# Start-up of the first batch: per-set query loads, weight and key splits moved between engines, and a new plan for the first attention set

A Trainium2 kernel in raw Bass, reviewed for correctness before it was run.

## The reference

~~~python
import numpy as np
import jax
import jax.numpy as jnp
def _softmax(x, axis=-1):
    return jax.nn.softmax(x, axis=axis)
def _gelu(x):
    return jax.nn.gelu(x, approximate=True)
def _silu(x):
    return jax.nn.silu(x)
def _sigmoid(x):
    return jax.nn.sigmoid(x)
def _layernorm(x, axis=-1, eps=1e-05):
    m = jnp.mean(x, axis=axis, keepdims=True)
    v = jnp.var(x, axis=axis, keepdims=True)
    return (x - m) / jnp.sqrt(v + eps)
def _scatter_add(tgt, idx, src, axis=0):
    return tgt.at[idx].add(src)
def _segment_sum(src, seg, n):
    return jax.ops.segment_sum(src, seg, n)
kernel_name = 'mk_seq_preln_d1_jaxref_r8_3b5cac'
def setup_inputs(seed: int=0):
    np.random.seed(seed)
    _w = jnp.asarray
    def _L0_attn_setup():
        import jax, jax.numpy as jnp
        import numpy as np
        B, T, C, H = (2, 256, 128, 16)
        D = C // H
        def _alibi_slopes(n_heads):
            return 2.0 ** (-(8.0 / n_heads) * jnp.arange(1, n_heads + 1, dtype=jnp.float32))
        key = jax.random.key(seed)
        k1, k2, k3 = jax.random.split(key, 3)
        return {'x': jax.random.normal(k1, (B, T, C), dtype=jnp.float32), 'w_attn': jax.random.normal(k2, (C, 3 * C), dtype=jnp.float32) * 0.02, 'b_attn': jnp.zeros((3 * C,), dtype=jnp.float32), 'w_proj': jax.random.normal(k3, (C, C), dtype=jnp.float32) * 0.02, 'b_proj': jnp.zeros((C,), dtype=jnp.float32)}
    _L0_attn_in = _L0_attn_setup()
    def _L0_ffn_setup():
        import jax, jax.numpy as jnp
        import numpy as np
        TEMPERATURE = 0.5
        CAPACITY_FACTOR = 1.25
        TOP_K = 1
        key = jax.random.key(seed)
        ks = jax.random.split(key, 5)
        B, S, D, H, E = (4, 256, 128, 256, 8)
        s = 0.02
        return {'x': jax.random.normal(ks[0], (B, S, D), jnp.float32), 'gate_w': jax.random.normal(ks[1], (E, D), jnp.float32) * s, 'gate_b': jnp.zeros((E,), jnp.float32), 'rms_w': jnp.ones((E,), jnp.float32), 'w1': jax.random.normal(ks[2], (E, D, H), jnp.float32) * s, 'b1': jnp.zeros((E, H), jnp.float32), 'w2': jax.random.normal(ks[3], (E, H, D), jnp.float32) * s, 'b2': jnp.zeros((E, D), jnp.float32)}
    _L0_ffn_in = _L0_ffn_setup()
    _d = {'L0_attn_x': _L0_attn_in['x'], 'L0_attn_w_attn': _L0_attn_in['w_attn'], 'L0_attn_b_attn': _L0_attn_in['b_attn'], 'L0_attn_w_proj': _L0_attn_in['w_proj'], 'L0_attn_b_proj': _L0_attn_in['b_proj'], 'L0_ffn_gate_w': _L0_ffn_in['gate_w'], 'L0_ffn_gate_b': _L0_ffn_in['gate_b'], 'L0_ffn_rms_w': _L0_ffn_in['rms_w'], 'L0_ffn_w1': _L0_ffn_in['w1'], 'L0_ffn_b1': _L0_ffn_in['b1'], 'L0_ffn_w2': _L0_ffn_in['w2'], 'L0_ffn_b2': _L0_ffn_in['b2']}
    _x0 = _d['L0_attn_x']
    _d['L0_attn_x'] = jax.random.normal(jax.random.fold_in(jax.random.key(seed), 1), (4, 512, 128), dtype=_x0.dtype)
    del _x0
    return _d
def reference(L0_attn_x, L0_attn_w_attn, L0_attn_b_attn, L0_attn_w_proj, L0_attn_b_proj, L0_ffn_gate_w, L0_ffn_gate_b, L0_ffn_rms_w, L0_ffn_w1, L0_ffn_b1, L0_ffn_w2, L0_ffn_b2):
    def _L0_attn_ref(x, w_attn, b_attn, w_proj, b_proj):
        import jax, jax.numpy as jnp
        import numpy as np
        B, T, C, H = (2, 256, 128, 16)
        D = C // H
        def _alibi_slopes(n_heads):
            return 2.0 ** (-(8.0 / n_heads) * jnp.arange(1, n_heads + 1, dtype=jnp.float32))
        b, t, c = x.shape
        qkv = (x @ w_attn + b_attn).reshape(b, t, 3, H, D).transpose(2, 0, 3, 1, 4)
        q, k, v = (qkv[0], qkv[1], qkv[2])
        scores = jnp.einsum('bhtd,bhsd->bhts', q, k) / jnp.sqrt(jnp.float32(D))
        slopes = _alibi_slopes(H)
        pos = jnp.arange(t, dtype=scores.dtype)
        scores = scores + slopes[None, :, None, None] * pos[None, None, None, :]
        causal = jnp.tril(jnp.ones((t, t), dtype=bool))
        scores = jnp.where(causal[None, None], scores, -jnp.inf)
        attn = jax.nn.softmax(scores, axis=-1)
        y = jnp.einsum('bhts,bhsd->bhtd', attn, v)
        y = y.transpose(0, 2, 1, 3).reshape(b, t, c)
        return y @ w_proj + b_proj
    def _L0_ffn_ref(x, gate_w, gate_b, rms_w, w1, b1, w2, b2):
        import jax, jax.numpy as jnp
        import numpy as np
        TEMPERATURE = 0.5
        CAPACITY_FACTOR = 1.25
        TOP_K = 1
        B, S, D = x.shape
        E = gate_w.shape[0]
        xf = x.reshape(-1, D)
        N = xf.shape[0]
        logits = xf @ gate_w.T + gate_b
        eps = jnp.finfo(logits.dtype).eps
        ms = jnp.mean(logits * logits, axis=-1, keepdims=True)
        logits = logits * jax.lax.rsqrt(ms + eps) * rms_w
        gates = jax.nn.softmax(logits / TEMPERATURE, axis=-1)
        g, idx = jax.lax.top_k(gates, TOP_K)
        g, idx = (g[:, 0], idx[:, 0])
        capacity = min(int(np.ceil(N * TOP_K / E * CAPACITY_FACTOR)), N)
        counts = jnp.zeros((E,), jnp.int32).at[idx].add(1)
        active = (counts > 0) & (capacity >= 1)
        mask = active[idx].astype(gates.dtype)
        masked = g * mask
        norm_g = masked / (masked + 1e-06)
        h = jax.nn.gelu(jnp.einsum('nd,edh->neh', xf, w1) + b1, approximate=False)
        y = jnp.einsum('neh,ehd->ned', h, w2) + b2
        out = (y * norm_g[:, None, None]).sum(axis=1)
        return out.reshape(B, S, D)
    x = L0_attn_x
    x = x + _L0_attn_ref(_layernorm(x, axis=-1), L0_attn_w_attn, L0_attn_b_attn, L0_attn_w_proj, L0_attn_b_proj)
    x = x + _L0_ffn_ref(_layernorm(x, axis=-1), L0_ffn_gate_w, L0_ffn_gate_b, L0_ffn_rms_w, L0_ffn_w1, L0_ffn_b1, L0_ffn_w2, L0_ffn_b2)
    return x
_drawn_inputs = setup_inputs
def setup_inputs(seed=0):
    import zlib
    import numpy as np
    out = dict(_drawn_inputs(seed))
    spreads = {'L0_attn_b_attn': (0.0, 0.392),
     'L0_attn_b_proj': (0.0, 0.1),
     'L0_ffn_gate_b': (0.0, 0.8),
     'L0_ffn_rms_w': (1.0, 0.6),
     'L0_ffn_b1': (0.0, 0.1),
     'L0_ffn_b2': (0.0, 0.1)}
    factors = {'L0_attn_w_attn': 4.022, 'L0_ffn_gate_w': 8.0}
    for name, (base, spread) in spreads.items():
        noise = np.random.default_rng([zlib.crc32(name.encode()), seed]).standard_normal(out[name].shape)
        drawn = base * np.exp(spread * noise) if base else spread * noise
        out[name] = jnp.asarray(drawn.astype(out[name].dtype))
    for name, factor in factors.items():
        out[name] = (out[name] * factor).astype(out[name].dtype)
    return out
~~~

## The kernel before

This version passed the check below.

Parts that the change does not touch are left out, as marked.

~~~python
from contextlib import ExitStack
from concourse import mybir
ALU = mybir.AluOpType
ACT = mybir.ActivationFunctionType
AX = mybir.AxisListType
F32 = mybir.dt.float32
F32R = mybir.dt.float32r
BF16 = mybir.dt.bfloat16
I32 = mybir.dt.int32
P = 128
QUADS = 4
QR = P // QUADS
TERMS = 3
MASKED = -3.0e38
MASKED_SCORE = -1.0e30
EPS_LN = 1e-5
EPS_F32 = 1.1920929e-07
EPS_GATE = 1e-6
RSQRT_GUESS = 0x5F3759DF
V_BANKS, A_BANKS = 3, 3
KINDS = 3
ROW_D, ROW_Q, CONST_TERM = 16, 4, 3
ALIBI_D, MAX_D = 4, 6
MAX_ROWS = MAX_D * ROW_D + CONST_TERM
C_IDENT, C_MASK, C_KEY, C_QUERY, C_QUAD = 0, 128, 640, 1152, 1156
PLACES = 16
EARLY_PLAN = {
    "max": (-1, 0, 2, 3, 4, 5, 6, 8, 9, 9, 11), "take_max": (12,),
    "exp": (4, 4, 5, 6, 8, 8, 9, 11, 11, 13, 14, 14), "pv": (11, 15), "pv_last": (0,),
}
LATER_PLAN = {
    "max": (-1, -1, 2, 3, 4, 5, 6, 7, 9, 10, 11), "take_max": (13,),
    "exp": (4, 5, 6, 7, 8, 9, 10, 10, 12, 13, 14, 15), "pv": (12, 15), "pv_last": (0,),
}
STAGES = {
    "y_low": (2, 14, 0), "y_high": (0, 4, 1), "y_norm": (0, 5, 1), "attention": (0, 7, 1),
    "z_norm": (0, 13, 1), "z": (0, 15, 1), "logits": (2, 4, 1), "route": (2, 13, 1), "gates": (3, 13, 1),
    "ffn": (1, 14, 2), "x_stats": (0, 15, -1), "x_norm": (1, 7, -1), "x": (1, 10, -1), "k": (1, 12, -1),
    "q": (1, 15, -1), "v": (1, 14, -1), "b2": (2, 15, 0),
}
SCALAR_STAGES = {
    "k_high": (1, 7, -1), "q_high": (1, 11, -1), "gates": (3, 1, 1),
}
TILES = (5, 1, 5, 5)
LAST_TILES = (2, 2, 4)
FFN1_AT = (1, 1, 2, 2, 4)
FFN2_AT = (4, 7, 9, 11, 14)
FFN_TAIL_AT, LOGITS_TAIL_AT = 4, 8
# ... lines 49 to 52 left out
def block_kernel(nc, x, w_attn, w_proj, w1, w2, columns, rows, consts, out):
    B, T, C = x.shape
    H = 16
    D = C // H
    NT = w2.shape[1]
    E = (columns.shape[1] - NT - 2) // 2
    TB = T // P
    SETS = H // QUADS
    UNITS = KINDS * QUADS
    HB = 6
    Q_LOADS = 16 * TERMS
    K_LOADS = 16 * 2
    K_LOW_LOADS = 16
    assert C == P and T == 512 and D == 8 and NT == 16
    MAX_UNITS = [(3, (0,)), (2, (0,)), (3, (1,)), (2, (1,)), (1, (0, 1)), (3, (2,)), (2, (2,)),
                 (3, (3,)), (2, (3,)), (1, (2, 3)), (0, (0, 1, 2, 3))]
    KEY_BLOCKS = [[0], [1, 3], [2]]
    KIND_AT = [0, 512, 1024]
    PCOLS = 1280
    with ExitStack() as ctx:
        def sb(name, shape, dt=F32):
            return ctx.enter_context(nc.sbuf_tensor(name, shape, dt))
        def bank(name):
            return ctx.enter_context(nc.psum_tensor(name, [P, 512], F32))
        def sem(name):
            return ctx.enter_context(nc.semaphore(name))
# ... lines 79 to 160 left out
        ident_set = sem("ident_set")
        warm_set = sem("warm_set")
        wa_loaded = sem("wa_loaded")
        rows_loaded = sem("rows_loaded")
        wp_loaded = sem("wp_loaded")
        w1_loaded = sem("w1_loaded")
        w2_loaded = sem("w2_loaded")
        xres_loaded = sem("xres_loaded")
        q_loaded = sem("q_loaded")
        k_loaded = [[sem(f"k_loaded{half}{q}") for q in range(QUADS)] for half in range(2)]
        k_low_loaded = [[sem(f"k_low_loaded{half}{q}") for q in range(QUADS)] for half in range(2)]
        m_loaded = sem("m_loaded")
        stored = sem("stored")
        wa_split = sem("wa_split")
        w1_split = sem("w1_split")
        w2_split = sem("w2_split")
        hidden_split = sem("hidden_split")
        v_const = sem("v_const")
        zeros_set = sem("zeros_set")
        mask_ready = sem("mask_ready")
        q_const = sem("q_const")
        k_const = sem("k_const")
        v_filled = sem("v_filled")
        v_freed = sem("v_freed")
        e_filled = sem("e_filled")
        e_freed = sem("e_freed")
# ... lines 187 to 213 left out
        gate_in = sem("gate_in")
        gate_exp = sem("gate_exp")
        ffn2_done = sem("ffn2_done")
        b2_ready = sem("b2_ready")
        ffn_evacuated = sem("ffn_evacuated")
        result_ready = sem("result_ready")
        x_view = x.rearrange("b (n p) c -> b p n c", p=P)
        out_view = out.rearrange("b (n p) c -> b p n c", p=P)
        def q_count(b):
            return Q_LOADS * b + 16 * max(0, b - 2)
        def next_set(b, s):
            return (b, s + 1) if s < SETS - 1 else (b + 1, 0)
        def plan(n):
            return EARLY_PLAN if n <= SETS else LATER_PLAN
        def planned(b, s, k, what):
            return [unit for unit, place in enumerate(plan(SETS * b + s)[what]) if place == k]
        def maxima_due(n, k):
            units = []
            for ahead in (1, 2):
                for unit, place in enumerate(plan(n + ahead - 1)["max"]):
                    at = place if (n + ahead) % SETS else max(place, 0)
                    if at == k - PLACES * (ahead - 1) and n + ahead < SETS * B:
                        units.append(((n + ahead) // SETS, (n + ahead) % SETS, unit))
            return units
        def chunk(b, s):
            n = SETS * b + s - SETS - 1
            if n < 0:
                return 0, range(0)
            sizes = LAST_TILES if b == B - 1 and s > 0 else TILES
            first = sum(sizes[:n % SETS])
            return n // SETS, range(first, first + sizes[n % SETS])
        def send_k(queue, part, half, g, q, loaded):
            rows = QR * q + half * QR // 2
            queue.dma_start(k_stack[ROW_Q * q + g::ROW_D, 2 * half:2 * half + 2, q, :].bitcast(F32),
                            part[rows:rows + QR // 2, :].bitcast(F32)).then_inc(loaded, 16)
        def inverse_sqrt(engine, settle, y, src, scale, eps, v, t, fused=False):
            settle(engine.tensor_scalar(v, src, scale, eps, ALU.mult, ALU.add))
            settle(engine.tensor_scalar(y.bitcast(I32), v.bitcast(I32), -0.5, float(RSQRT_GUESS), ALU.mult, ALU.add))
            for _ in range(3):
                if fused:
                    settle(engine.scalar_tensor_tensor(out=t, in0=y, scalar=-0.5, in1=y, op0=ALU.mult, op1=ALU.mult))
                    settle(engine.tensor_tensor(t, t, v, ALU.mult))
                    settle(engine.scalar_tensor_tensor(out=y, in0=t, scalar=1.5, in1=y, op0=ALU.add, op1=ALU.mult))
                else:
                    settle(engine.tensor_tensor(t, y, y, ALU.mult))
                    settle(engine.tensor_tensor(t, t, v, ALU.mult))
                    settle(engine.tensor_scalar(t, t, -0.5, 1.5, ALU.mult, ALU.add))
                    settle(engine.tensor_tensor(y, y, t, ALU.mult))
        block = ctx.enter_context(nc.Block())
        @block.sync
        def _(sp):
            def load_x(b):
                if b >= 1:
                    sp.wait_ge(xn_ready, b)
                sp.dma_start(x_in[:], x_view[b]).then_inc(x_loaded, 16)
            def load_residual(b):
                if b >= 1:
                    sp.wait_ge(xb_ready, b)
                sp.dma_start(x_res[:], x_view[b]).then_inc(xres_loaded, 16)
            def load_q(b):
                if b >= 2:
                    sp.wait_ge(e_filled, UNITS * SETS * (b - 1))
                    sp.dma_start(q_stack[b % 2][MAX_ROWS:MAX_ROWS + 2 * ROW_D - CONST_TERM:ROW_Q, :, :].bitcast(F32),
                                 zeros[0:2 * QUADS * SETS, :]).then_inc(q_loaded, 16)
                if b < 2:
                    sp.wait_ge(q_const, SETS * (b + 1))
                for g, part in ((0, 0), (1, 0), (2, 1)):
                    sp.wait_ge(q_split, 2 * b + part + 1)
                    sp.dma_start(q_stack[b % 2][g::ROW_Q, :, :].bitcast(F32),
                                 (q_hi, q_lo)[part][:].bitcast(F32)).then_inc(q_loaded, 16)
            def load_k(b, half, quads=range(QUADS)):
                if b == 0:
                    sp.wait_ge(k_const, QUADS * (half + 1))
                else:
                    sp.wait_ge(e_filled, UNITS * (SETS * (b - 1) + 2 * half + 2))
                sp.wait_ge(k_split, 2 * b + 1)
                for q in quads:
                    for g in (0, 2):
                        send_k(sp, k_hi, half, g, q, k_loaded[half][q])
            def load_max(b, s):
                sp.wait_ge(m_ready, SETS * b + s + 1)
                for r, part in ((MAX_ROWS, m_hi), (MAX_ROWS + ROW_D, m_lo)):
                    sp.dma_start(q_stack[b % 2][r:r + ROW_D - CONST_TERM:ROW_Q, s, :].bitcast(F32),
                                 part[:].bitcast(F32)).then_inc(m_loaded, 16)
            def store(b):
                sp.wait_ge(result_ready, b + 1)
                sp.dma_start(out_view[b], result[:]).then_inc(stored, 16)
            load_x(0)
            sp.dma_start(cst[:, C_KEY:], consts[:, C_KEY:]).then_inc(cst_loaded, 16)
            sp.dma_start(w_attn_sb[:], w_attn).then_inc(wa_loaded, 16)
            sp.dma_start(cst[:, C_MASK:C_KEY], consts[:, C_MASK:C_KEY]).then_inc(mask_loaded, 16)
            sp.dma_start(cols_sb[:], columns).then_inc(rows_loaded, 16)
            sp.dma_start(rows_sb[:], rows.to_broadcast([P, rows.shape[1]])).then_inc(rows_loaded, 16)
            sp.dma_start(w1_sb[:], w1).then_inc(w1_loaded, 16)
            load_k(0, 0, [0])
            load_q(0)
            load_k(0, 0, [3])
            load_k(0, 1)
            sp.dma_start(w_proj_sb[:], w_proj).then_inc(wp_loaded, 16)
            sp.dma_start(w2_sb[:], w2).then_inc(w2_loaded, 16)
            load_residual(0)
            load_x(1)
            load_max(0, 0)
            for b in range(B):
                for s in range(SETS):
                    if s == 0 and b >= 1:
                        load_k(b, 1)
                        load_residual(b)
                        if b + 1 < B:
                            load_x(b + 1)
                    if s == 1 and b >= 2:
                        store(b - 2)
                    if s == 2 and b + 1 < B:
                        load_k(b + 1, 0)
                        load_q(b + 1)
                    if next_set(b, s)[0] < B:
                        load_max(*next_set(b, s))
            store(B - 2)
            store(B - 1)
            sp.wait_ge(stored, 16 * B)
        @block.gpsimd
        def _(pool):
            def split(src, hi, lo, done, step):
                pool.tensor_copy(hi, src).then_inc(done, 1)
                pool.wait_ge(done, step + 1)
                pool.tensor_tensor(lo, src, hi.bitcast(F32), ALU.subtract).then_inc(done, 1)
            def split_low(b, part):
                full, hi, lo, parts, loads, count = (
                    (k_full, k_hi, k_lo, k_split, k_low_loaded[0] + k_low_loaded[1], K_LOW_LOADS * b),
                    (q_full, q_hi, q_lo, q_split, [q_loaded], q_count(b)))[part]
                pool.wait_ge(parts, 2 * b + 1)
                if b >= 1:
                    for loaded in loads:
                        pool.wait_ge(loaded, count)
                pool.tensor_tensor(lo[:], full[:], hi[:].bitcast(F32), ALU.subtract).then_inc(parts, 1)
            def set_ones(tile, e):
                slots = tile[:].rearrange("p n (s e) q i -> p (n s) e q i", e=2)[:, :, e, :, :]
                pool.memset(slots[:, :, :, 16 + 8 * e:24 + 8 * e], 1.0).then_inc(v_const, 1)
            def load_k_low(b, half):
                if b == 0:
                    pool.wait_ge(k_const, QUADS * (half + 1))
                else:
                    pool.wait_ge(e_filled, UNITS * (SETS * (b - 1) + 2 * half + 2))
                pool.wait_ge(k_split, 2 * b + 2)
                for q in range(QUADS):
                    send_k(pool, k_lo, half, 1, q, k_low_loaded[half][q])
# ... lines 360 to 364 left out
            def x_rstd(b):
                pool.wait_ge(x_stats_ready, b + 1)
                inverse_sqrt(pool, settle, rstd1[:], mv1[:, :, 1], 1.0, EPS_LN, var[:, 0, :], var[:, 1, :])
                pool.sem_inc(x_rstd_ready, 1)
            def z_rstd(b):
                pool.wait_ge(z_stats_ready, b + 1)
                inverse_sqrt(pool, settle, rstd2[:], mv2[:, :, 1], 1.0, EPS_LN, var[:, 0, :], var[:, 1, :])
                pool.sem_inc(z_rstd_ready, 1)
            def norm_logits(b):
                pool.wait_ge(square_ready, b + 1)
                inverse_sqrt(pool, settle, inverse_rms[:], mean_square[:], 1.0 / E, EPS_F32, var[:, 0, :], var[:, 1, :])
                settle(pool.tensor_tensor(lg2[:], lg[:], inverse_rms[:].unsqueeze(2).to_broadcast([P, TB, E]), ALU.mult))
                pool.tensor_tensor(lg[:], lg2[:], rms_rows.unsqueeze(1).to_broadcast([P, TB, E]),
                                   ALU.mult).then_inc(logits_normed, 1)
            pool.memset(zeros[:], 0.0).then_inc(zeros_set, 1)
            pool.wait_ge(zeros_set, 1)
            pool.affine_select(out=ident, in_=zeros[:, 0:P], compare_op=ALU.not_equal, fill=1.0, base=0,
                               pattern=[[1, P]], channel_multiplier=-1).then_inc(ident_set, 1)
            pool.affine_select(out=ident_bf[:], in_=zeros[:, 0:P], compare_op=ALU.not_equal, fill=1.0, base=0,
                               pattern=[[1, P]], channel_multiplier=-1).then_inc(mask_ready, 1)
            pool.affine_select(out=score_mask[:], in_=zeros[:, 0:P], compare_op=ALU.is_ge, fill=MASKED_SCORE, base=0,
                               pattern=[[1, P]], channel_multiplier=-1).then_inc(mask_ready, 1)
            pool.wait_ge(wa_loaded, 16)
            split(w_attn_sb[:], w_attn_hi[:], w_attn_lo[:], wa_split, 0)
            pool.wait_ge(xn_ready, 1)
            settle(pool.memset(v_ones[0][:], 0.0))
            for e in range(2):
                set_ones(v_ones[0], e)
            split_low(0, 0)
            load_k_low(0, 0)
            load_k_low(0, 1)
            settle(pool.memset(v_ones[1][:], 0.0))
            for e in range(2):
                set_ones(v_ones[1], e)
            def residual(b):
                pool.wait_ge(xres_loaded, 16 * (b + 1))
                if b >= 1:
                    pool.wait_ge(x2_ready, b)
                pool.tensor_tensor(xb_res[:], x_res[:], b_proj_rows.unsqueeze(1).to_broadcast([P, TB, C]),
                                   ALU.add).then_inc(xb_ready, 1)
            for b in range(B):
                for s in range(SETS):
# ... lines 407 to 409 left out
                    if s == 1 and b + 1 < B:
                        x_rstd(b + 1)
                        split_low(b + 1, 0)
                        split_low(b + 1, 1)
                    if s == 2 and b + 1 < B:
# ... lines 415 to 417 left out
                    if b == 0 and s == 0:
                        pool.wait_ge(w1_loaded, 16)
                        split(w1_sb[:], w1_hi[:], w1_lo[:], w1_split, 0)
                        pool.wait_ge(rows_loaded, 32)
                        split(gate_sb, gate_parts[:, 0:E], gate_parts[:, E:2 * E], w1_split, 2)
                    if s == 2:
                        residual(b)
            pool.wait_ge(e_filled, UNITS * SETS * B)
            pool.wait_ge(w2_loaded, 16)
            split(w2_sb[:].rearrange("p n c -> p (n c)"), w2_hi, w2_lo, w2_split, 0)
            norm_logits(B - 1)
        @block.scalar
        def _(act):
# ... lines 431 to 434 left out
            def exp_unit(b, s, kind, q):
                n = SETS * b + s
                unit = UNITS * n + QUADS * kind + q
                act.wait_ge(e_filled, unit + 1)
                if n >= 2 and kind == 0 and q == 0:
                    act.wait_ge(pv_done, n - 1)
                cols = 128 * sum(TB - j for j in KEY_BLOCKS[kind])
                act.activation(probs[:, n % 2, q, KIND_AT[kind]:KIND_AT[kind] + cols],
                               a_bank()[:, 0:cols], ACT.Exp).then_inc(e_freed, 1)
            def evacuate_pv(b, half):
                act.wait_ge(pv_done, SETS * b + 2 * half + 2)
                if b >= 1:
                    act.wait_ge(y_norm_ready, 2 * (b - 1) + half + 1)
                act.activation(y_raw[:, half, :], pv_bank[:], ACT.Copy).then_inc(pv_evacuated, 1)
            def gelu_tile(b, m):
                n = NT * b + m
                act.wait_ge(g_filled, n + 1)
                if b == 0 and m == 0:
                    act.wait_ge(rows_loaded, 32)
                    act.wait_ge(w1_split, 2)
                if n >= HB:
                    act.wait_ge(ffn2_done, n - HB + 1)
                act.activation(hidden[:, n % HB, :], a_bank()[:], ACT.Gelu,
                               bias=b1_cols[:, m:m + 1]).then_inc(g_freed, 1)
            def evacuate_ffn(b):
                act.wait_ge(ffn2_done, NT * (b + 1))
                if b == 0:
                    act.wait_ge(b2_ready, 1)
                else:
                    act.wait_ge(result_ready, b)
                act.activation(ffn_T[:], ffn_bank[:], ACT.Identity, bias=b2_sum[:, 0:1]).then_inc(ffn_evacuated, 1)
            def gate_exponentials(b):
                act.wait_ge(gate_in, b + 1)
                act.activation(lge[:], lg2[:], ACT.Exp, scale=2.0).then_inc(gate_exp, 1)
            def split_high(b, part):
                full, hi, ready, parts, loads, count = (
                    (k_full, k_hi, k_ready, k_split, k_loaded[0] + k_loaded[1], K_LOADS * b),
                    (q_full, q_hi, q_ready, q_split, [q_loaded], q_count(b)))[part]
                act.wait_ge(ready, b + 1)
                if b >= 1:
                    for loaded in loads:
                        act.wait_ge(loaded, count)
                act.activation(hi[:], full[:], ACT.Copy).then_inc(parts, 1)
            def q_constants(i):
                for s in range(SETS):
                    act.activation(q_stack[i][:, s, :], zeros[:], ACT.Identity,
                                   bias=cst[:, C_QUERY + s:C_QUERY + s + 1]).then_inc(q_const, 1)
            def k_constants(half):
                for q in range(QUADS):
                    act.activation(k_stack[:, 2 * half:2 * half + 2, q, :],
                                   cst[:, C_KEY:C_KEY + T].unsqueeze(1).to_broadcast([P, 2, T]),
                                   ACT.Copy, scale=cst[:, C_QUAD + q:C_QUAD + q + 1]).then_inc(k_const, 1)
            act.wait_ge(zeros_set, 1)
            act.activation(lge[:], zeros[:, 0:TB * E].rearrange("p (n e) -> p n e", n=TB), ACT.Exp)
            act.wait_ge(cst_loaded, 16)
            k_constants(0)
            q_constants(0)
            split_high(0, 0)
            split_high(0, 1)
            act.wait_ge(k_const, QUADS)
            act.wait_ge(k_split, 1)
            for q in (1, 2):
                for g in (0, 2):
                    send_k(act, k_hi, 0, g, q, k_loaded[0][q])
            k_constants(1)
            q_constants(1)
            for b in range(B):
                for s in range(SETS):
                    if s == 1 and b >= 2:
                        evacuate_ffn(b - 2)
                    fb, tiles = chunk(b, s)
                    for i, m in enumerate(tiles):
                        if s == 0 and i == 2:
                            evacuate_pv(b - 1, 1)
                        gelu_tile(fb, m)
                    if s == 0 and b >= 1 and not tiles:
# ... lines 511 to 513 left out
                    for unit in range(UNITS):
                        exp_unit(b, s, unit // QUADS, unit % QUADS)
                        for stage, of in due(SCALAR_STAGES, b, s, unit, B):
                            if stage == "gates":
                                gate_exponentials(of)
                            if stage == "k_high" and of >= 1:
                                split_high(of, 0)
                            if stage == "q_high" and of >= 1:
                                split_high(of, 1)
# ... lines 523 to 533 left out
        def _(pe):
            uses = [0]
            a_uses = []
            def v_bank():
                n = uses[0]
                uses[0] += 1
                if n >= V_BANKS:
                    pe.wait_ge(v_freed, n - V_BANKS + 1)
                return v_ring[n % V_BANKS]
            def a_bank(freed, count):
# ... lines 544 to 555 left out
            def transpose_x(b):
                pe.wait_ge(xn_ready, b + 1)
                if b == 0:
                    pe.wait_ge(ident_set, 1)
# ... lines 560 to 562 left out
                last.then_inc(v_filled, 1)
            def project_qk(b, part):
                pe.wait_ge(xT_ready, b + 1)
                if b == 0:
                    pe.wait_ge(wa_split, 2)
                cols = slice(part * C, (part + 1) * C)
                dst = v_bank()
                split_product(dst[:], (w_attn_hi[:, cols], w_attn_lo[:, cols]),
                              (xT_hi[:], xT_lo[:])).then_inc(v_filled, 1)
            def project_v(b):
                cols = slice(2 * C, 3 * C)
                dst = v_bank()
                for n in range(TB):
                    tok = slice(n * P, (n + 1) * P)
                    last = split_product(dst[:, tok], (xT_hi[:, tok], xT_lo[:, tok]),
                                         (w_attn_hi[:, cols], w_attn_lo[:, cols]))
                last.then_inc(v_filled, 1)
            def max_unit(b, s, k):
                if k == 0 and b < 2 and s == 0:
                    pe.wait_ge(q_const, SETS * (b + 1))
                if k == 0 and b == 0 and s % 2 == 0:
                    pe.wait_ge(k_const, QUADS * (s // 2 + 1))
                if k == 0:
                    pe.wait_ge(q_loaded, q_count(b + 1))
                n, quads = MAX_UNITS[k]
                if n == TB - 1 and s % 2 == 0:
                    pe.wait_ge(k_loaded[s // 2][quads[0]], K_LOADS * (b + 1))
                    pe.wait_ge(k_low_loaded[s // 2][quads[0]], K_LOW_LOADS * (b + 1))
                cols = P * (n + 1)
                dst = v_bank()[:, 0:len(quads) * cols].rearrange("p (q t) -> p q t", t=cols)
                pe.matmul(dst, q_stack[b % 2][:, s, n * P:(n + 1) * P],
                          k_stack[:, s, quads[0]:quads[-1] + 1, 0:cols], start=True, stop=True).then_inc(v_filled, 1)
            def transpose_max(b, s):
                n = SETS * b + s
                pe.wait_ge(max_ready, n + 1)
                dst = v_bank()
                pe.transpose(dst[0:TB * QUADS, 0:P], row_max[:, n % 2, :], ident).then_inc(v_filled, 1)
            def exp_unit(b, s, k):
# ... lines 601 to 604 left out
                if k == 0:
                    pe.wait_ge(m_loaded, 32 * (n + 1))
                dst = a_bank(e_freed, UNITS * n + k + 1)
                at = 0
# ... lines 609 to 614 left out
                pe.matmul(diagonal, ident_bf[:], score_mask[:].unsqueeze(1).to_broadcast([P, blocks, P]),
                          start=False, stop=True, skip_group_check=True).then_inc(e_filled, 1)
            def pv(b, s, kind):
                n = SETS * b + s
                pe.wait_ge(e_freed, UNITS * n + QUADS * (kind + 1))
# ... lines 620 to 636 left out
                if kind == KINDS - 1:
                    last.then_inc(pv_done, 1)
            def transpose_y(b, half):
                pe.wait_ge(pv_evacuated, 2 * b + half + 1)
                dst = v_bank()
                for n in range(TB):
# ... lines 643 to 650 left out
            def project_y(b):
                pe.wait_ge(yT_ready, b + 1)
                if b == 0:
                    pe.wait_ge(wp_loaded, 16)
                dst = v_bank()
                for n in range(TB):
# ... lines 657 to 683 left out
            def ffn2(b, m):
                n = NT * b + m
                pe.wait_ge(g_freed, n + 1)
                if b == 0 and m == 0:
                    pe.wait_ge(w2_loaded, 16)
                if b >= 1 and m == 0:
                    pe.wait_ge(ffn_evacuated, b)
# ... lines 691 to 799 left out
        def _(dve):
            uses = [0]
            steps = [0]
            def v_bank():
                uses[0] += 1
                dve.wait_ge(v_filled, uses[0])
                return v_ring[(uses[0] - 1) % V_BANKS]
            def settle(ins):
                steps[0] += 1
                ins.then_inc(dve_step, 1)
                dve.wait_ge(dve_step, steps[0])
            def split(src, hi, lo, freed, ready):
                settle(dve.tensor_copy(hi, src))
                settle(dve.tensor_tensor(lo, src, hi.bitcast(F32), ALU.subtract))
                dve.sem_inc(freed, 1)
                dve.sem_inc(ready, 1)
            def statistics(src, stats, mv, ready):
                for n in range(TB):
                    ins = dve.bn_stats(stats[:, n, :], src[:, n, :])
                settle(ins)
                for n in range(TB):
                    ins = dve.bn_aggr(mv[:, n, :], stats[:, n, :])
                ins.then_inc(ready, 1)
            def normalise(src, mv, rstd, dst, ready):
                for n in range(TB):
                    ins = dve.tensor_scalar(dst[:, n, :], src[:, n, :], mv[:, n, 0:1], rstd[:, n:n + 1],
                                            ALU.subtract, ALU.mult)
                ins.then_inc(ready, 1)
            def take_x(b):
                dve.wait_ge(x_loaded, 16 * (b + 1))
                if b >= 1:
                    dve.wait_ge(xn_ready, b)
                statistics(x_in, stats1, mv1, x_stats_ready)
            def root_x():
# ... lines 834 to 836 left out
            def root_z(b):
                dve.wait_ge(z_stats_ready, b + 1)
                inverse_sqrt(dve, settle, rstd2[:], mv2[:, :, 1], 1.0, EPS_LN, rt[:, 0, :], rt[:, 1, :], fused=True)
                dve.sem_inc(z_rstd_ready, 1)
            def normalise_x(b):
                dve.wait_ge(x_stats_ready, b + 1)
                dve.wait_ge(x_rstd_ready, b + 1)
                if b >= 1:
                    dve.wait_ge(xT_ready, b)
                normalise(x_in, mv1, rstd1, xn, xn_ready)
            def normalise_z(b):
                dve.wait_ge(z_stats_ready, b + 1)
                dve.wait_ge(z_rstd_ready, b + 1)
                normalise(x2[b % 2], mv2, rstd2, z, z_ready)
            def take_xT(b):
                bank_ = v_bank()
                split(bank_[:], xT_hi[:], xT_lo[:], v_freed, xT_ready)
            def take_q(b):
                bank_ = v_bank()
                if b == 0:
                    dve.wait_ge(rows_loaded, 32)
                else:
                    dve.wait_ge(q_split, 2 * b)
                settle(dve.tensor_scalar(q_full[:], bank_[:], bq, float(D) ** -0.5, ALU.add, ALU.mult))
                dve.sem_inc(v_freed, 1)
                dve.sem_inc(q_ready, 1)
            def split_q_low():
                dve.wait_ge(q_split, 1)
                dve.tensor_tensor(q_lo[:], q_full[:], q_hi[:].bitcast(F32), ALU.subtract).then_inc(q_split, 1)
            def take_k(b):
                bank_ = v_bank()
                if b == 0:
                    dve.wait_ge(rows_loaded, 32)
                else:
                    dve.wait_ge(k_split, 2 * b)
                settle(dve.tensor_scalar(k_full[:], bank_[:], bk, None, ALU.add))
                dve.sem_inc(v_freed, 1)
                dve.sem_inc(k_ready, 1)
            def take_v(b):
                bank_ = v_bank()
                if b < 2:
                    dve.wait_ge(v_const, 2 * (b + 1))
                else:
                    dve.wait_ge(pv_done, SETS * (b - 1))
                for s in range(SETS):
                    at = 8 * (s % 2)
                    src = bank_[:].rearrange("p (n q s i) -> p n q s i", n=TB, q=QUADS, s=SETS)[:, :, :, s, :]
                    bias = bv_rows.rearrange("p (a q s i) -> p a q s i", a=1, q=QUADS, s=SETS)[:, :, :, s, :]
                    ins = dve.tensor_tensor(v_ones[b % 2][:, :, s, :, at:at + D], src,
                                            bias.to_broadcast([P, TB, QUADS, D]), ALU.add)
                settle(ins)
                dve.sem_inc(v_freed, 1)
                dve.sem_inc(v_ready, 1)
            def max_unit(b, s, k):
                n = SETS * b + s
# ... lines 892 to 894 left out
                for i, q in enumerate(quads):
                    at = i * cols
                    ins = dve.tensor_tensor_reduce(unused[:, (uses[0] - 1) % V_BANKS, at:at + cols],
# ... lines 898 to 900 left out
                                                   row_max[:, n % 2, q * TB + t:q * TB + t + 1])
                ins.then_inc(v_freed, 1)
                if k == len(MAX_UNITS) - 1:
                    dve.wait_ge(v_freed, uses[0])
                    dve.sem_inc(max_ready, 1)
            def take_max(b, s):
                n = SETS * b + s
                bank_ = v_bank()
                if n >= 1:
                    dve.wait_ge(m_loaded, 32 * n)
                src = bank_[0:TB * QUADS, 0:P]
                settle(dve.tensor_scalar(m_hi[:], src, -1.0, None, ALU.mult))
# ... lines 913 to 915 left out
                dve.sem_inc(m_ready, 1)
            def take_y(b, half):
                bank_ = v_bank()
                rows = bank_[:].rearrange("p (g r) -> p g r", r=QR)
# ... lines 920 to 942 left out
            def take_logits(b):
# ... lines 944 to 949 left out
                settle(dve.tensor_tensor(lg2[:], lg[:], lg[:], ALU.mult))
                dve.tensor_reduce(mean_square[:], lg2[:], AX.X, ALU.add).then_inc(square_ready, 1)
            def route(b):
                dve.wait_ge(logits_normed, b + 1)
                settle(dve.tensor_reduce(rt[:, 3, :], lg[:], AX.X, ALU.max))
                dve.tensor_tensor(lg2[:], lg[:], rt[:, 3, :].unsqueeze(2).to_broadcast([P, TB, E]),
                                  ALU.subtract).then_inc(gate_in, 1)
            def take_gates(b):
                dve.wait_ge(gate_exp, b + 1)
# ... lines 959 to 974 left out
            def split_hidden(m):
# ... lines 976 to 982 left out
                dve.tensor_tensor(hidden_lo[:, i, :], hidden[:, n % HB, :], hidden_hi[:, i, :].bitcast(F32),
                                  ALU.subtract).then_inc(hidden_split, 1)
            def side(b, s, k):
                for stage, of in due(STAGES, b, s, k, B):
# ... lines 987 to 1006 left out
                    if stage == "b2" and of == 0:
                        dve.tensor_reduce(b2_sum[:], b2_cols, AX.X, ALU.add).then_inc(b2_ready, 1)
                    if stage == "x_stats":
                        take_x(of)
# ... lines 1011 to 1014 left out
                    if stage == "q":
                        take_q(of)
                    if stage == "k":
                        take_k(of)
                    if stage == "v":
                        take_v(of)
            dve.memset(unused[:, 0, :], 1.0).then_inc(warm_set, 1)
            take_x(0)
            root_x()
            normalise_x(0)
            take_xT(0)
            take_k(0)
            take_q(0)
            split_q_low()
            take_v(0)
            dve.wait_ge(mask_loaded, 16)
            for k in range(len(MAX_UNITS)):
                max_unit(0, 0, k)
            take_max(0, 0)
            for k in range(PLACES):
                for unit in maxima_due(-1, k):
                    if unit[1] == 1:
                        max_unit(*unit)
            for b in range(B):
                for s in range(SETS):
                    for k in range(PLACES):
                        side(b, s, k)
                        for unit in maxima_due(SETS * b + s, k):
                            max_unit(*unit)
                        if planned(b, s, k, "take_max") and next_set(b, s)[0] < B:
                            take_max(*next_set(b, s))
            take_y(B - 1, 1)
            take_yT(B - 1)
# ... lines 1048 to 1060 left out
def constants(H, T):
    import numpy as np
    SETS = H // QUADS
# ... lines 1064 to 1084 left out
def kernel(**inputs):
# ... lines 1086 to 1090 left out
    E, C, F = w1.shape
# ... lines 1092 to 1106 left out
    args = [nc.dram_tensor(name, v.shape, mybir.dt.from_np(v.dtype), kind="ExternalInput").ap()
            for name, v in arrays.items()]
    args.append(nc.dram_tensor("out", x.shape, F32, kind="ExternalOutput").ap())
# ... lines 1110 to 1113 left out
~~~

## The change

The change shortens the time to the first attention set. Queries of batch 0 are loaded set by set: set 0 goes first on its own semaphore, with transfers shared between the sync and scalar queues, and set 3 and the late weights are deferred. The `w_attn` split moves from gpsimd to scalar and vector, and the vector engine writes the first `k_hi`, `k_lo`, `q_hi` and `q_lo` directly. `FIRST_PLAN` pulls set 1's maxima and set 0's exponentials forward.

~~~diff
--- before.py
+++ after.py
@@ -26,8 +26,12 @@
 PLACES = 16
 EARLY_PLAN = {
     "max": (-1, 0, 2, 3, 4, 5, 6, 8, 9, 9, 11), "take_max": (12,),
     "exp": (4, 4, 5, 6, 8, 8, 9, 11, 11, 13, 14, 14), "pv": (11, 15), "pv_last": (0,),
+}
+FIRST_PLAN = {
+    "max": (-1, -1, -1, -1, -1, -1, 0, 1, 2, 3, 4), "take_max": (6,),
+    "exp": (0, 1, 2, 3, 4, 5, 6, 7, 8, 9, 10, 11), "pv": (9, 12), "pv_last": (0,),
 }
 LATER_PLAN = {
     "max": (-1, -1, 2, 3, 4, 5, 6, 7, 9, 10, 11), "take_max": (13,),
     "exp": (4, 5, 6, 7, 8, 9, 10, 10, 12, 13, 14, 15), "pv": (12, 15), "pv_last": (0,),
@@ -166,8 +170,9 @@
         w1_loaded = sem("w1_loaded")
         w2_loaded = sem("w2_loaded")
         xres_loaded = sem("xres_loaded")
         q_loaded = sem("q_loaded")
+        first_q_loaded = sem("first_q_loaded")
         k_loaded = [[sem(f"k_loaded{half}{q}") for q in range(QUADS)] for half in range(2)]
         k_low_loaded = [[sem(f"k_low_loaded{half}{q}") for q in range(QUADS)] for half in range(2)]
         m_loaded = sem("m_loaded")
         stored = sem("stored")
@@ -219,13 +224,13 @@
         result_ready = sem("result_ready")
         x_view = x.rearrange("b (n p) c -> b p n c", p=P)
         out_view = out.rearrange("b (n p) c -> b p n c", p=P)
         def q_count(b):
-            return Q_LOADS * b + 16 * max(0, b - 2)
+            return Q_LOADS * (b + SETS - 2 if b else 0) + 16 * max(0, b - 2)
         def next_set(b, s):
             return (b, s + 1) if s < SETS - 1 else (b + 1, 0)
         def plan(n):
-            return EARLY_PLAN if n <= SETS else LATER_PLAN
+            return FIRST_PLAN if n == 0 else EARLY_PLAN if n <= SETS else LATER_PLAN
         def planned(b, s, k, what):
             return [unit for unit, place in enumerate(plan(SETS * b + s)[what]) if place == k]
         def maxima_due(n, k):
             units = []
@@ -245,8 +250,13 @@
         def send_k(queue, part, half, g, q, loaded):
             rows = QR * q + half * QR // 2
             queue.dma_start(k_stack[ROW_Q * q + g::ROW_D, 2 * half:2 * half + 2, q, :].bitcast(F32),
                             part[rows:rows + QR // 2, :].bitcast(F32)).then_inc(loaded, 16)
+        def send_max(queue, row, part, b, s):
+            queue.dma_start(q_stack[b % 2][row:row + ROW_D - CONST_TERM:ROW_Q, s, :].bitcast(F32),
+                            part[:].bitcast(F32)).then_inc(m_loaded, 16)
+        def send_q(queue, g, part, s, loaded):
+            queue.dma_start(q_stack[0][g::ROW_Q, s, :].bitcast(F32), part[s::SETS, :].bitcast(F32)).then_inc(loaded, 16)
         def inverse_sqrt(engine, settle, y, src, scale, eps, v, t, fused=False):
             settle(engine.tensor_scalar(v, src, scale, eps, ALU.mult, ALU.add))
             settle(engine.tensor_scalar(y.bitcast(I32), v.bitcast(I32), -0.5, float(RSQRT_GUESS), ALU.mult, ALU.add))
             for _ in range(3):
@@ -274,14 +284,19 @@
                 if b >= 2:
                     sp.wait_ge(e_filled, UNITS * SETS * (b - 1))
                     sp.dma_start(q_stack[b % 2][MAX_ROWS:MAX_ROWS + 2 * ROW_D - CONST_TERM:ROW_Q, :, :].bitcast(F32),
                                  zeros[0:2 * QUADS * SETS, :]).then_inc(q_loaded, 16)
-                if b < 2:
+                if b == 1:
                     sp.wait_ge(q_const, SETS * (b + 1))
                 for g, part in ((0, 0), (1, 0), (2, 1)):
                     sp.wait_ge(q_split, 2 * b + part + 1)
                     sp.dma_start(q_stack[b % 2][g::ROW_Q, :, :].bitcast(F32),
                                  (q_hi, q_lo)[part][:].bitcast(F32)).then_inc(q_loaded, 16)
+            def load_rest_of_q(sets):
+                sp.wait_ge(q_split, 2)
+                for s in sets:
+                    for g, part in ((0, q_hi), (1, q_hi), (2, q_lo)):
+                        send_q(sp, g, part, s, q_loaded)
             def load_k(b, half, quads=range(QUADS)):
                 if b == 0:
                     sp.wait_ge(k_const, QUADS * (half + 1))
                 else:
@@ -291,11 +306,11 @@
                     for g in (0, 2):
                         send_k(sp, k_hi, half, g, q, k_loaded[half][q])
             def load_max(b, s):
                 sp.wait_ge(m_ready, SETS * b + s + 1)
-                for r, part in ((MAX_ROWS, m_hi), (MAX_ROWS + ROW_D, m_lo)):
-                    sp.dma_start(q_stack[b % 2][r:r + ROW_D - CONST_TERM:ROW_Q, s, :].bitcast(F32),
-                                 part[:].bitcast(F32)).then_inc(m_loaded, 16)
+                send_max(sp, MAX_ROWS, m_hi, b, s)
+                if (b, s) != (0, 0):
+                    send_max(sp, MAX_ROWS + ROW_D, m_lo, b, s)
             def store(b):
                 sp.wait_ge(result_ready, b + 1)
                 sp.dma_start(out_view[b], result[:]).then_inc(stored, 16)
             load_x(0)
@@ -305,16 +320,17 @@
             sp.dma_start(cols_sb[:], columns).then_inc(rows_loaded, 16)
             sp.dma_start(rows_sb[:], rows.to_broadcast([P, rows.shape[1]])).then_inc(rows_loaded, 16)
             sp.dma_start(w1_sb[:], w1).then_inc(w1_loaded, 16)
             load_k(0, 0, [0])
-            load_q(0)
+            sp.wait_ge(q_const, SETS)
+            sp.wait_ge(q_split, 1)
+            send_q(sp, 0, q_hi, 0, first_q_loaded)
+            send_q(sp, 1, q_hi, 0, first_q_loaded)
             load_k(0, 0, [3])
+            load_rest_of_q((1, 2))
             load_k(0, 1)
-            sp.dma_start(w_proj_sb[:], w_proj).then_inc(wp_loaded, 16)
-            sp.dma_start(w2_sb[:], w2).then_inc(w2_loaded, 16)
-            load_residual(0)
+            load_max(0, 0)
             load_x(1)
-            load_max(0, 0)
             for b in range(B):
                 for s in range(SETS):
                     if s == 0 and b >= 1:
                         load_k(b, 1)
@@ -327,8 +343,13 @@
                         load_k(b + 1, 0)
                         load_q(b + 1)
                     if next_set(b, s)[0] < B:
                         load_max(*next_set(b, s))
+                    if b == 0 and s == 0:
+                        load_rest_of_q((SETS - 1,))
+                        load_residual(0)
+                        sp.dma_start(w_proj_sb[:], w_proj).then_inc(wp_loaded, 16)
+                        sp.dma_start(w2_sb[:], w2).then_inc(w2_loaded, 16)
             store(B - 2)
             store(B - 1)
             sp.wait_ge(stored, 16 * B)
         @block.gpsimd
@@ -383,15 +404,12 @@
             pool.affine_select(out=ident_bf[:], in_=zeros[:, 0:P], compare_op=ALU.not_equal, fill=1.0, base=0,
                                pattern=[[1, P]], channel_multiplier=-1).then_inc(mask_ready, 1)
             pool.affine_select(out=score_mask[:], in_=zeros[:, 0:P], compare_op=ALU.is_ge, fill=MASKED_SCORE, base=0,
                                pattern=[[1, P]], channel_multiplier=-1).then_inc(mask_ready, 1)
-            pool.wait_ge(wa_loaded, 16)
-            split(w_attn_sb[:], w_attn_hi[:], w_attn_lo[:], wa_split, 0)
-            pool.wait_ge(xn_ready, 1)
+            pool.wait_ge(xT_ready, 1)
             settle(pool.memset(v_ones[0][:], 0.0))
             for e in range(2):
                 set_ones(v_ones[0], e)
-            split_low(0, 0)
             load_k_low(0, 0)
             load_k_low(0, 1)
             settle(pool.memset(v_ones[1][:], 0.0))
             for e in range(2):
@@ -469,36 +487,41 @@
             def split_high(b, part):
                 full, hi, ready, parts, loads, count = (
                     (k_full, k_hi, k_ready, k_split, k_loaded[0] + k_loaded[1], K_LOADS * b),
                     (q_full, q_hi, q_ready, q_split, [q_loaded], q_count(b)))[part]
-                act.wait_ge(ready, b + 1)
+                act.wait_ge(ready, b)
                 if b >= 1:
                     for loaded in loads:
                         act.wait_ge(loaded, count)
                 act.activation(hi[:], full[:], ACT.Copy).then_inc(parts, 1)
             def q_constants(i):
                 for s in range(SETS):
                     act.activation(q_stack[i][:, s, :], zeros[:], ACT.Identity,
                                    bias=cst[:, C_QUERY + s:C_QUERY + s + 1]).then_inc(q_const, 1)
-            def k_constants(half):
-                for q in range(QUADS):
+            def k_constants(half, quads):
+                for q in quads:
                     act.activation(k_stack[:, 2 * half:2 * half + 2, q, :],
                                    cst[:, C_KEY:C_KEY + T].unsqueeze(1).to_broadcast([P, 2, T]),
                                    ACT.Copy, scale=cst[:, C_QUAD + q:C_QUAD + q + 1]).then_inc(k_const, 1)
             act.wait_ge(zeros_set, 1)
             act.activation(lge[:], zeros[:, 0:TB * E].rearrange("p (n e) -> p n e", n=TB), ACT.Exp)
             act.wait_ge(cst_loaded, 16)
-            k_constants(0)
+            k_constants(0, (0, 1))
+            act.wait_ge(wa_loaded, 16)
+            act.activation(w_attn_hi[:], w_attn_sb[:], ACT.Copy).then_inc(wa_split, 1)
+            k_constants(0, (2, 3))
             q_constants(0)
-            split_high(0, 0)
-            split_high(0, 1)
             act.wait_ge(k_const, QUADS)
             act.wait_ge(k_split, 1)
             for q in (1, 2):
                 for g in (0, 2):
                     send_k(act, k_hi, 0, g, q, k_loaded[0][q])
-            k_constants(1)
+            act.wait_ge(q_split, 2)
+            send_q(act, 2, q_lo, 0, first_q_loaded)
+            k_constants(1, range(QUADS))
             q_constants(1)
+            act.wait_ge(m_ready, 1)
+            send_max(act, MAX_ROWS + ROW_D, m_lo, 0, 0)
             for b in range(B):
                 for s in range(SETS):
                     if s == 1 and b >= 2:
                         evacuate_ffn(b - 2)
@@ -581,9 +604,13 @@
                 if k == 0 and b < 2 and s == 0:
                     pe.wait_ge(q_const, SETS * (b + 1))
                 if k == 0 and b == 0 and s % 2 == 0:
                     pe.wait_ge(k_const, QUADS * (s // 2 + 1))
-                if k == 0:
+                if k == 0 and b == 0 and s == 0:
+                    pe.wait_ge(first_q_loaded, Q_LOADS)
+                elif k == 0 and b == 0 and s < SETS - 1:
+                    pe.wait_ge(q_loaded, Q_LOADS * (SETS - 2))
+                elif k == 0:
                     pe.wait_ge(q_loaded, q_count(b + 1))
                 n, quads = MAX_UNITS[k]
                 if n == TB - 1 and s % 2 == 0:
                     pe.wait_ge(k_loaded[s // 2][quads[0]], K_LOADS * (b + 1))
@@ -852,24 +879,34 @@
                 bank_ = v_bank()
                 split(bank_[:], xT_hi[:], xT_lo[:], v_freed, xT_ready)
             def take_q(b):
                 bank_ = v_bank()
-                if b == 0:
-                    dve.wait_ge(rows_loaded, 32)
-                else:
-                    dve.wait_ge(q_split, 2 * b)
+                dve.wait_ge(q_split, 2 * b)
                 settle(dve.tensor_scalar(q_full[:], bank_[:], bq, float(D) ** -0.5, ALU.add, ALU.mult))
                 dve.sem_inc(v_freed, 1)
                 dve.sem_inc(q_ready, 1)
-            def split_q_low():
+            def first_parts():
+                dve.wait_ge(rows_loaded, 32)
+                bank_ = v_bank()
+                settle(dve.tensor_scalar(k_hi[:], bank_[:], bk, None, ALU.add))
+                dve.sem_inc(k_split, 1)
+                settle(dve.scalar_tensor_tensor(out=k_lo[:], in0=bank_[:], scalar=bk, in1=k_hi[:].bitcast(F32),
+                                                op0=ALU.add, op1=ALU.subtract))
+                dve.sem_inc(k_split, 1)
+                dve.sem_inc(v_freed, 1)
+                bank_ = v_bank()
+                settle(dve.tensor_scalar(q_full[:], bank_[:], bq, float(D) ** -0.5, ALU.add, ALU.mult))
+                dve.sem_inc(v_freed, 1)
+                dve.tensor_copy(q_hi[:], q_full[:]).then_inc(q_split, 1)
                 dve.wait_ge(q_split, 1)
                 dve.tensor_tensor(q_lo[:], q_full[:], q_hi[:].bitcast(F32), ALU.subtract).then_inc(q_split, 1)
+            def low_weights():
+                dve.wait_ge(wa_split, 1)
+                dve.tensor_tensor(w_attn_lo[:], w_attn_sb[:], w_attn_hi[:].bitcast(F32),
+                                  ALU.subtract).then_inc(wa_split, 1)
             def take_k(b):
                 bank_ = v_bank()
-                if b == 0:
-                    dve.wait_ge(rows_loaded, 32)
-                else:
-                    dve.wait_ge(k_split, 2 * b)
+                dve.wait_ge(k_split, 2 * b)
                 settle(dve.tensor_scalar(k_full[:], bank_[:], bk, None, ALU.add))
                 dve.sem_inc(v_freed, 1)
                 dve.sem_inc(k_ready, 1)
             def take_v(b):
@@ -1021,12 +1058,11 @@
             dve.memset(unused[:, 0, :], 1.0).then_inc(warm_set, 1)
             take_x(0)
             root_x()
             normalise_x(0)
+            low_weights()
             take_xT(0)
-            take_k(0)
-            take_q(0)
-            split_q_low()
+            first_parts()
             take_v(0)
             dve.wait_ge(mask_loaded, 16)
             for k in range(len(MAX_UNITS)):
                 max_unit(0, 0, k)
~~~

## The check

The check is the build for the chip, then a run in the instruction-level simulator with its race detector on. The run must end, and the outputs must be finite and agree with the reference within bounds. The ways it can end:

A. it passes
B. a data race: two accesses to the same memory (SBUF, PSUM or DRAM) that nothing orders, a PSUM bank conflict among them
C. a semaphore race: a wait that different increments can meet, or an increment or clear that is not ordered with a wait and can change what the wait sees
D. deadlock or hang: instructions wait on each other for ever, whether the build finds the cycle, the simulator stops, or the run times out
E. NaN or inf turns up in an output or on the way
F. wrong values: finite, but they differ from the reference by more than the check allows
G. a read of memory that was never written or still holds another tile's data, or an access out of bounds
H. the build refuses the kernel: no space, an operand or instruction that the hardware rules do not allow, or a check of the builder such as low-precision accumulation
I. the chip stops the program with an error

## The review, before the run

**Least trusted: the scalar queue's query load.** `q_constants(0)` makes ACT write `q_stack[0][:, s, :]` on all partitions, signalling `q_const`. Later ACT issues `send_q(act, 2, q_lo, 0, first_q_loaded)`, a DMA that writes partitions 2, 6, ..., 126 of `q_stack[0][:, 0, :]`. These are the same bytes, so the second write must follow the first.

SP's share is guarded by `sp.wait_ge(q_const, SETS)`. ACT's share comes after three waits:
- `act.wait_ge(k_const, QUADS)` covers only the four key-constant activations, all issued before `q_constants(0)`, and ACT's activations before them.
- `act.wait_ge(k_split, 1)` is now raised by DVE in `first_parts`.
- `act.wait_ge(q_split, 2)` is also raised by DVE.

Tracing DVE back: it waits for `x_loaded`, `wa_split >= 1`, `v_filled` and `rows_loaded`. The `wa_split` increment sits on ACT's `w_attn_hi` copy, again before `q_constants(0)`. In the code shown, PE first waits for `q_const` in `max_unit(0, 0, 0)`, after the projections. No semaphore chain runs from the constant write to this DMA.

Program order alone does not help. The Trainium skill (PSUM — Partial Sum Buffer) says a sequencer waits for earlier instructions to be dispatched, not to complete. The kernel follows that elsewhere: ACT waits on its own `k_const` before `send_k`, and Pool settles its memset before `set_ones`.

By time the constants should finish several microseconds before `q_split` reaches 2, so values would be right. A detector that works by ordering should still report the pair. `act.wait_ge(q_const, SETS)` before `send_q` would close it.

**ACT's `send_max` is safe.** `m_ready >= 1` follows DVE, `v_filled`, and PE's `q_const >= 4`.

**`q_loaded` counts.** Sets 1 and 2 give 6 × 16 = 96; set 3 gives 48, total 144 = `q_count(1)`. Batch 1 adds 48 to 192, batch 2 adds 64 to 256, batch 3 reaches 320. All match `q_count`. Set 3's loads follow `m_ready >= 2`, so they cannot help meet the 96. `load_q(1)` needs `q_split >= 3`, which needs ACT past 144.

**`first_q_loaded`.** Two SP transfers and one ACT transfer make 48, as PE waits.

**`m_loaded`.** SP's `m_hi` plus ACT's `m_lo` make 32 for set 0; DVE waits for 32 before overwriting either.

**`k_split`, `q_split`, `k_ready`, `q_ready`.** `first_parts` raises both splits to 2. `take_k` and `take_q` now start at batch 1, so `act.wait_ge(ready, b)` is the right count.

**Reuse of `q_hi` and `q_lo`.** Batch 1 waits for `q_loaded >= 144`. The last of those loads follow `m_ready >= 2`, after PE consumed `first_q_loaded`. Ordered.

**`w_attn` split.** ACT waits for `wa_loaded`, DVE waits for `wa_split >= 1`, PE for 2. Safe.

**Key parts.** `k_lo` is (bank + bk) − k_hi, with one PSUM input; the bank is freed only after both settled reads. The rounding matches the old path. `k_full` is not read in batch 0.

**Layout.** The old load flattened 32 rows × 4 sets from 128 query rows, so `part[s::SETS, :]` is set s. Shapes are [32, 512] on both sides.

**Deadlock.** SP passes the `k_const >= 8` wait of `load_k(0, 1)` after ACT passes `q_split >= 2`. Pool's `k_const >= 8` has the same source. ACT's `m_ready` wait needs only transfers already issued. Set 3's query load is issued during set 0; its maxima start at place 15 of set 1.

**Plan.** Set 1's units 0 to 5 come from `maxima_due(-1, 15)`, after `take_max(0, 0)` on DVE; three banks cycle normally. The PE driver is omitted, so a matching order there is assumed. Exponential groups precede their `pv` places 9 and 12.

**Moved loads.** `w_proj`, `w2` and the residual keep their consumer waits.

Chances: A 0.30, B 0.60, C 0.03, D 0.03, E 0.00, F 0.01, G 0.01, H 0.02, I 0.00.

Forecast: B.

## The result

The version failed with a data race.

~~~text
RaceCondition: Single-core race (core 0)
WRITE(q_stack0) without proper synchronization with prior op WRITE(q_stack0) which is Activation instruction #7, but this WRITE is only synchronized with Activation instructions through #6. The current op is SDMA packets on HWDGE queue of Activation (qActDynamicHW) engines 0,1,2,3,4,5,6,7,8,9,10,11,12,13,14,15 (#4 on engine 0).
Prior Instruction I-698 : ACT Activation out=[dt.float32r@q_stack0_set:[[2048, 128], [1, 512]]] in=[dt.float32@zeros_set:[[512, 128], [1, 512]], dt.float32@cst_set+1152:[[1160, 128], [1, 1]], 1, 0] func=ActivationFunctionType.Identity  update:S[q_const]++1
Current Instruction I-709 : ACT DMACopy wait:S[q_split]>=2 out=[dt.float32@q_stack0_set+4096:[[8192, 32], [1, 512]]] in=[dt.float32@q_lo_set:[[2048, 32], [1, 512]]] queue=qActDynamicHW mode=Copy oob_is_err=True cce_op=AluOpType.bypass single_packet=False ant_dge_precooked=False  update:S[first_q_loaded]+=16
~~~

## The repair

A later version passed the same check. Against the failing version:

~~~diff
--- before.py
+++ after.py
@@ -509,18 +509,19 @@
             act.wait_ge(wa_loaded, 16)
             act.activation(w_attn_hi[:], w_attn_sb[:], ACT.Copy).then_inc(wa_split, 1)
             k_constants(0, (2, 3))
             q_constants(0)
             act.wait_ge(k_const, QUADS)
             act.wait_ge(k_split, 1)
             for q in (1, 2):
                 for g in (0, 2):
                     send_k(act, k_hi, 0, g, q, k_loaded[0][q])
+            act.wait_ge(q_const, SETS)
             act.wait_ge(q_split, 2)
             send_q(act, 2, q_lo, 0, first_q_loaded)
             k_constants(1, range(QUADS))
             q_constants(1)
             act.wait_ge(m_ready, 1)
             send_max(act, MAX_ROWS + ROW_D, m_lo, 0, 0)
             for b in range(B):
                 for s in range(SETS):
                     if s == 1 and b >= 2:
~~~

## Why

**The fault.** Two instructions started from the scalar queue write the same rows of `q_stack[0]`, and nothing makes the second wait for the first to finish.

The first is set 0's pass of `q_constants(0)`. It runs `act.activation(q_stack[i][:, s, :], zeros[:], ACT.Identity,` over all 128 partitions. The tool prints it as the prior instruction. Its output has no offset, and its bias is `cst_set+1152`, which is `C_QUERY + 0`, so `s` is 0.

The second is `send_q(act, 2, q_lo, 0, first_q_loaded)`. The printed output `q_stack0_set+4096:[[8192, 32], [1, 512]]` starts at partition 2 (a partition row is 2048 elements) and steps by 4 partitions. That is `g::ROW_Q` with `g` = 2 and `s` = 0. Those 32 rows of 512 elements lie wholly inside the constant write.

**Why nothing orders them.** In code order, ACT has three waits between the two writes:
- `act.wait_ge(k_const, QUADS)` is met by the four activations of `k_constants(0, (0, 1))` and `k_constants(0, (2, 3))`.
- `act.wait_ge(k_split, 1)` is met by DVE in `first_parts`.
- `act.wait_ge(q_split, 2)` is met by DVE in `first_parts`.

The last key-constant activation is the activation directly before set 0's query constant. This matches the message: the DMA is synchronised through #6, and the write in conflict is #7.

DVE's chain adds nothing later. In the code shown, its only tie to ACT's work is `dve.wait_ge(wa_split, 1)`, and the `w_attn_hi` copy stands before `q_constants(0)`. Sharing a queue does not help either. ACT's sequencer starts the DMA, SDMA engines move the bytes, and the activation may still be running.

**How the change made it.** Before it, all three query transfers of batch 0 were on SP, behind `sp.wait_ge(q_const, SETS * (b + 1))`. The change kept `sp.wait_ge(q_const, SETS)` for the two `q_hi` transfers of set 0. It moved set 0's `q_lo` transfer to ACT, where no wait on `q_const` came with it.

**The repair.** The single added line is `act.wait_ge(q_const, SETS)`, placed before `act.wait_ge(q_split, 2)`. At that point only `q_constants(0)` has raised `q_const`, by 1 for each of four sets; `q_constants(1)` comes later on the same engine. The value 4 therefore means that all four constant writes have completed, set 0's among them.

The wait cannot block for ever, because its four producers stand earlier on the same queue. It is a cure: it makes the DMA depend on the completion of the write, and does not just hide the pair from the checker. A wait for 1 would seem to cover set 0 alone (not run).

The repair is that one line and the later version passed. So the changed counts of `q_loaded`, `FIRST_PLAN`, the moved splits, the deferred loads and ACT's `send_max` needed no correction for this check.

**Not settled.** The failing run stopped at the race, so it does not show whether the output would have been right under the simulator's timing. What the extra wait costs in time is not shown.

## On a chip

The hazard is real on a chip: the Trainium skill (PSUM — Partial Sum Buffer) says the sequencer waits only for earlier instructions to be dispatched, so the DMA may be issued while the constant activation is still writing. If the constant landed last, the rows meant for set 0's `q_lo` would hold the constant, and the scores would be computed from it without an error; how far off they would be is not shown. DVE's chain after the `w_attn_hi` copy is long, so timing probably favours the right order, but nothing enforces it and no chip run is shown.

## The review in hindsight

The review was right on the pair, the cause and the letter. The deciding step was to take ACT's own `send_q` apart from SP's, list its three waits, and ask which activation each one proves finished: "covers only the four key-constant activations, all issued before `q_constants(0)`". It then followed DVE back to the `w_attn_hi` copy and found no later link to ACT. The line it proposed, `act.wait_ge(q_const, SETS)` before `send_q`, is the line of the repair.

One step is weaker. "By time the constants should finish several microseconds before `q_split` reaches 2, so values would be right" is given without any arithmetic, and the failing run ended before values could settle it. The forecast did not rest on it. The counts it cleared for `q_loaded`, `first_q_loaded`, `m_loaded` and the splits are consistent with the repaired version passing unchanged in those places.

## What to carry to other kernels

When a transfer moves from one issuing queue to another, list every wait that guarded it on the old queue and find each one, or a chain that implies it, on the new queue. An engine that writes a buffer and then starts a DMA over the same bytes must wait on its own write's semaphore, or on a chain that implies that write's completion (as `m_ready` does for ACT's `send_max`), or execute an explicit drain between the two, because being earlier on the same queue means dispatched, not complete. For each wait, name the last instruction it proves finished: here `k_const` stopped one activation short of the write that mattered.
